# A change to a kernel

A Trainium2 kernel in raw Bass. Each change is traced through the code before it is run; then its result is given, and at the end why.

## The inputs

The reference program's inputs, by name, type and shape:

~~~text
L0_attn_hidden_states: float32 [2, 4096, 256]
L0_attn_Wq: float32 [256, 256]
L0_attn_Wk: float32 [256, 256]
L0_attn_Wv: float32 [256, 256]
L0_attn_Wo: float32 [256, 256]
L0_attn_norm_w: float32 [32]
L0_ffn_Wg: float32 [8, 256, 256]
L0_ffn_Wu: float32 [8, 256, 256]
L0_ffn_Wd: float32 [8, 256, 256]
L0_ffn_Wr: float32 [256, 8]
L0_ffn_temperature: float32 [1]
~~~

## The kernel

This version passes the check below. Parts that the changes do not touch are left out, as marked.

~~~python
import math
from contextlib import ExitStack
import concourse.bass as bass
from concourse import mybir
B, S, HID = 2, 4096, 256
H, D = 8, 32
E, INNER = 8, 256
P = 128
KT = HID // P
HG = H * D // P
HPG = H // HG
MT = INNER // P
ROWS = 256
BLOCKS = S // ROWS
TILES = B * ROWS // P
TOK = TILES * P
VA = D + 1
C = 64
PAIR = 2 * VA
LN_EPS = 1e-5
RMS_EPS = 1e-5
DENOM_EPS = 1.0
CENTER = 1.0 / math.e
LOWER = 0.5 - math.log(4.0 / 3.0)
UPPER = 0.5
TINY = 1e-8
STEPS = [
# ... lines 28 to 30 left out
    [],
    [("q", 1), ("kv", 1)],
    [("keep_x1",)],
    [("kt", 0), ("su", 0)],
    [],
    [("s", 0), ("kt", 1)],
    [],
    [("o", 0), ("su", 1)],
    [],
    [("norm_stats", 0), ("s", 1)],
    [("norm_apply", 0)],
    [("o", 1), ("ot", 0)],
    [("norm_stats", 1)],
    [("wo", 0)],
    [("norm_apply", 1), ("ln2_stats", 0)],
    [("ot", 1)],
    [("ln2_apply", 0)],
    [("wo", 1), ("ln2_add", 0), ("ln3_stats", 0)],
    [("ln2_stats", 1)],
    [("ln3_apply", 0), ("ln2_apply", 1)],
    [("ln2_add", 1), ("ln3_stats", 1)],
    [("ft", 0)],
    [("ln3_apply", 1)],
    [("ft", 1), ("ft_out", 0), ("ft_out", 1)],
    [],
]
FIRST_STEPS = [
# ... lines 58 to 66 left out
    [("o", 1), ("norm_apply", 0)],
    [("ot", 0), ("norm_stats", 1)],
    [("wo", 0)],
    [("norm_apply", 1), ("ln2_stats", 0)],
    [("ot", 1)],
    [("ln2_apply", 0)],
    [("wo", 1), ("ln2_add", 0), ("ln3_stats", 0)],
# ... lines 74 to 82 left out
FIRST_WARM = {("kv", 0): 4, ("s", 0): 1, ("kv", 1): 2, ("s", 1): 3, ("o", 1): 4, ("ot", 0): 4, ("wo", 0): 5, ("ot", 1): 5,
              ("wo", 1): 4, ("ft", 0): 10, ("ft", 1): 14}
ROUTER = ("r",)
def psum_steps(steps):
    return [s for after in steps for s in after
            if s[0] in ("xt", "q", "kv", "kt", "s", "o", "su", "ot", "wo", "ft")] + [ROUTER]
PSUM_STEPS, FIRST_PSUM_STEPS = psum_steps(STEPS), psum_steps(FIRST_STEPS)
N_PSUM = len(PSUM_STEPS)
def build_program(nc, x, wq_t, wkv_t, wo_t, norm_w, wg, wu, wd, wr, temperature, out):
    f32, f32r = mybir.dt.float32, mybir.dt.float32r
    ALU, ACT, AX = mybir.AluOpType, mybir.ActivationFunctionType, mybir.AxisListType
    ctx = ExitStack()
    with ctx:
        def sb(name, shape, dt=f32):
            return ctx.enter_context(nc.sbuf_tensor(name, shape, dt))
        def sem(name):
            return ctx.enter_context(nc.semaphore(name))
# ... lines 100 to 109 left out
        half_inv_t = sb("half_inv_t", [P, 1])
        xs = sb("xs", [P, TILES, HID])
        rows = sb("rows", [P, TILES, HID])
        xt_hi, xt_lo = sb("xt_hi", [P, KT, TOK], f32r), sb("xt_lo", [P, KT, TOK], f32r)
        q_t = sb("q_t", [P, HG, TOK])
        k_sb = sb("k_sb", [P, TILES, H * D])
        v_sb = sb("v_sb", [P, TILES, H, VA])
        kz = sb("kz", [P, HG, 2, 2 * P])
        shared = sb("shared", [P, TILES * HID])
        prob = rows[:, :, :].rearrange("p t n -> p (t n)").rearrange("p (r b n c) -> p r b n c", r=2, b=2, c=C)
        o_n = shared[:, :].rearrange("p (a b h d) -> p a b h d", a=2, b=2, h=H)
        fin = shared[:, :].rearrange("p (t n) -> p t n", t=TILES)
        state = sb("state", [P, B, 4, 2, HG * PAIR])
        o_sb0 = sb("o_sb0", [P, 2, H, VA])
        o_sq = sb("o_sq", [P, 2, H, VA])
        ot_hi, ot_lo = (xt[:, 0, :].rearrange("p (b n) -> p b n", b=B) for xt in (xt_hi, xt_lo))
# ... lines 126 to 130 left out
        NSTAGE = 6
# ... lines 132 to 138 left out
        rstd1, rstd2, rstd3, rstd4 = (sb(f"rstd{n}", [P, TILES]) for n in (1, 2, 3, 4))
        shift1, shift2, shift3, shift4 = (sb(f"shift{n}", [P, TILES]) for n in (1, 2, 3, 4))
        den2, ssq = sb("den2", [P, 2, H]), sb("ssq", [P, 2, H])
        rms_in, rms_f = sb("rms_in", [P, 2, H]), sb("rms_f", [P, 2, 2, H])
        ident = sb("ident", [P, P])
        causal = sb("causal", [P, 1, C])
        odd_even = sb("odd_even", [P, 2])
        before = sb("before", [P, 1, E, E])
        minus_half, minus_one = sb("minus_half", [P, 2, H]), sb("minus_one", [P, TILES])
        euler = sb("euler", [P, TILES, E])
        rz = sb("rz", [P, TILES, 2, E])
        logit, tanh, inh = (sb(n, [P, TILES, E]) for n in ("logit", "tanh", "inh"))
        off, neg_off, dist, zone, below = (sb(n, [P, TILES, E]) for n in ("off", "neg_off", "dist", "zone", "below"))
        expo, fallback, cube, rank = (sb(n, [P, TILES, E]) for n in ("expo", "fallback", "cube", "rank"))
        nearer, as_near = sb("nearer", [P, TILES, E, E]), sb("as_near", [P, TILES, E, E])
        diag = as_near[:, :, :, :].rearrange("p t a b -> p (t a b)")[:, 0:HPG * VA].rearrange("p (j v) -> p j v", j=HPG)
        kinds = sb("kinds", [P, 2, TILES, E])
        sums, guarded, chosen = (sb(n, [P, 2, TILES]) for n in ("sums", "guarded", "chosen"))
        route = sb("route", [P, TILES, E])
        def bank(name):
            return ctx.enter_context(nc.psum_tensor(name, [P, 512], f32))
        gate_ps = bank("gate_ps")
        up_ps = [bank(f"up_ps{m}") for m in range(MT)]
        down_ps = bank("down_ps")
        att_ps = ctx.enter_context(nc.psum_tensor("att_ps", [P, 4, 512], f32))
        def counter(name, per_block, before_first=0):
            return sem(name), per_block, before_first
        x_loaded = counter("x_loaded", 32)
        out_stored = counter("out_stored", 32, 32)
        att_done = counter("att_done", N_PSUM)
# ... lines 169 to 173 left out
        v_ready = counter("v_ready", 2)
        kz_ready = counter("kz_ready", 2)
        prob_ready = counter("prob_ready", 2)
        o_copied = counter("o_copied", 2)
        o_squared = counter("o_squared", 2)
        rms_in_ready = counter("rms_in_ready", 2)
        rms_ready = counter("rms_ready", 2)
        on_ready = counter("on_ready", 2)
        state_ready = counter("state_ready", 2)
        ot_hi_ready = counter("ot_hi_ready", 2)
        ot_ready = counter("ot_ready", 2)
        wo_copied = counter("wo_copied", 2)
        x1_ready = counter("x1_ready", 2)
# ... lines 187 to 195 left out
        logit_ready = counter("logit_ready", 1)
        tanh_ready = counter("tanh_ready", 1)
        dist_ready = counter("dist_ready", 1)
        fallback_ready = counter("fallback_ready", 1)
# ... lines 200 to 222 left out
        quarters_begun = sem("quarters_begun")
        dve_own, pool_own = sem("dve_own"), sem("pool_own")
        def reach(eng, count, block, k):
            s, per_block, first = count
            base, offset = block
            value = offset * per_block + k + first
            if isinstance(base, int):
                if base * per_block + value > first:
                    eng.wait_ge(s, base * per_block + value)
            else:
                eng.wait_ge(s, base * per_block + value)
        READ_OUT = {ROUTER: (rz_copied, 1)}
# ... lines 235 to 238 left out
        for p in range(2):
# ... lines 240 to 246 left out
            READ_OUT["ft", p] = (ft_ready, p + 1)
        def psum_order(a):
            return FIRST_PSUM_STEPS if isinstance(a[0], int) and a[0] + a[1] == 0 else PSUM_STEPS
        def number_of(step, a):
            return psum_order(a).index(step)
        def att_half(step, a):
            n = number_of(step, a) % 2
            columns = {"q": 512, "kv": 512, "s": 512, "su": B * HG * PAIR, "o": B * HPG * VA}.get(step[0], 256)
            return att_ps[:, 2 * n, :] if step[0] == "q" else att_ps[:, 2 * n:2 * n + 2, 0:columns]
        def is_last(f):
            return isinstance(f[0], int) and sum(f) == BLOCKS - 1
        def down_banks(f):
            return [down_ps[:, :]] + ([att_ps[:, n, :] for n in range(4)] if is_last(f) else [])
        def down_bank(e, p, f):
            banks = down_banks(f)
            return banks[(2 * e + p) % len(banks)]
        def down_is_read(eng, d, f):
            if d < 2:
                reach(eng, down_copied, f, d + 1)
            else:
                reach(eng, down_read, f, d - 1)
        UNITS = 3 * E
        def unit_src(u):
            return (wg, wu, wd)[u % 3][u // 3, :, :].rearrange("(k p) n -> p k n", p=P)
        def stage(u):
            n = (u + 4) % NSTAGE
            return n, late[:, 512 * n:512 * n + 512].rearrange("p (k n) -> p k n", k=2)
# ... lines 274 to 276 left out
        ATT_W = 3
        def rows_of(dram, b, row):
            return dram[b, bass.ds(row, ROWS), :].rearrange("(c p) n -> p c n", p=P)
        def halves(ap):
            return ap.rearrange("p (a n) -> p a n", a=2)
        def tiles_of(tensor, b):
            return tensor[:, b:TILES:B, :]
        def out_add(engine, eng, p, f):
            ts = slice(2 * p, 2 * p + 2)
            reach(eng, x1_copied, f, 1)
            reach(eng, fin_ready, f, p + 1)
            engine.tensor_tensor(x1_kept[:, ts, :], x1_kept[:, ts, :], fin[:, ts, :], ALU.add).then_inc(out_ready[0], 1)
        block_scope = ctx.enter_context(nc.Block())
        @block_scope.sync
        def _(sp):
            def load_x(row):
                for b in range(B):
                    sp.dma_start(tiles_of(xs, b), rows_of(x, b, row)).then_inc(x_loaded[0], 16)
            def store_out(block, row):
                for p in range(2):
                    reach(sp, out_ready, block, p + 1)
                    sp.dma_start(out[:, bass.ds(row + p * P, P), :].rearrange("b p n -> p b n"),
                                 x1_kept[:, 2 * p:2 * p + 2, :]).then_inc(out_stored[0], 16)
# ... lines 300 to 322 left out
        def _(pe):
            def products(dst, pairs, before_low=None):
                terms = [(lhs, r_hi) for lhs_parts, (r_hi, _) in pairs for lhs in lhs_parts]
                low_terms = [(l_hi, r_lo) for (l_hi, _), (_, r_lo) in pairs]
                for n, (lhs, rhs) in enumerate(terms + low_terms):
                    if n == len(terms) and before_low:
                        before_low()
                    last = nc.tensor.matmul(dst, lhs, rhs, start=n == 0, stop=n == len(terms + low_terms) - 1)
                return last
            def att_step(step, a):
                if step not in PSUM_STEPS:
                    return
                kind, dst, number = step[0], att_half(step, a), number_of(step, a)
# ... lines 336 to 369 left out
                elif kind == "s":
# ... lines 371 to 374 left out
                    for b in range(B):
                        for n in range(2 * HG):
                            g, j = divmod(n, 2)
                            for i in range(2):
                                for r in range(2):
                                    half, c = slice(64 * r, 64 * r + 64), b * P + C * i
                                    tok = 2 * p * P + c
                                    last = nc.tensor.matmul(dst[C * i:C * i + C, r, (4 * b + n) * C:(4 * b + n) * C + C],
                                                            kz[half, g, j, c:c + C], q_t[half, g, tok:tok + C],
                                                            start=True, stop=True)
                elif kind == "o":
                    p = step[1]
                    reach(pe, prob_ready, a, p + 1)
                    reach(pe, v_ready, a, p + 1)
                    reach(pe, state_ready, a, p + 1)
                    for b in range(B):
                        for i in range(2):
                            for g in range(HG):
                                tok = (2 * p + b) * P + C * i
                                nc.tensor.matmul(dst[C * g:C * g + C, i, b * HPG * VA:(b + 1) * HPG * VA],
                                                 q_t[:, g, tok:tok + C],
                                                 state[:, b, 2 * p + i, :, g * PAIR:g * PAIR + PAIR],
                                                 start=b == 0, stop=False)
                    for b in range(B):
                        for j in range(HPG):
                            for g in range(HG):
                                for i in range(2):
                                    chunk, c = slice(C * i, C * i + C), b * HPG * VA + j * VA
                                    last = nc.tensor.matmul(dst[C * g:C * g + C, i, c:c + VA],
                                                            prob[chunk, j // 2, b, 2 * g + j % 2, :],
                                                            v_sb[chunk, 2 * p + b, g * HPG + j, :],
                                                            start=False, stop=b == B - 1 and j == HPG - 1)
                elif kind == "su":
                    p = step[1]
                    if psum_order(a)[number - 2][0] != "kv":
# ... lines 410 to 440 left out
                elif kind == "r":
                    reach(pe, ft_ready, a, 2)
                    for t in range(TILES):
                        cols, ts = dst[:, 0, t * 2 * E:(t + 1) * 2 * E], slice(t * P, t * P + P)
                        for k in range(KT):
                            nc.tensor.matmul(cols, ft_hi[:, k, ts], wr_hl[:, k, :], start=k == 0, stop=False)
                            last = nc.tensor.matmul(cols, ft_lo[:, k, ts], wr_h0[:, k, :], start=False, stop=k == KT - 1)
                last.then_inc(att_done[0], 1)
            def up(e, m, f):
                c = slice(m * P, m * P + P)
                def into(dst, n):
                    return products(dst[:, :], [((w_hi[:, 3 * e + n, k, c], w_lo[:, 3 * e + n, k, c]),
                                                 (ft_hi[:, k, :], ft_lo[:, k, :])) for k in range(KT)],
                                    before_low=lambda: reach(pe, ft_ready, f, 2))
                reach(pe, ft_hi_ready, f, 2)
                reach(pe, silu_ready, f, 2 * e + m)
                into(gate_ps, 0).then_inc(gate_done[0], 1)
                reach(pe, h_ready, f, 2 * e + m - 1)
                into(up_ps[m], 1).then_inc(up_done[0], 1)
            def down(e, p, f):
                reach(pe, h_lo_ready, f, 2 * e + 2)
                earlier = 2 * e + p - len(down_banks(f))
                if earlier >= 0:
                    down_is_read(pe, earlier, f)
                elif earlier == -len(down_banks(f)):
                    reach(pe, down_read, f, 0)
                else:
                    reach(pe, rz_copied, f, 1)
                dst = down_bank(e, p, f)
                for t in range(2):
                    c = slice((2 * p + t) * P, (2 * p + t) * P + P)
                    last = products(dst[:, t * HID:t * HID + HID],
                                    [((h_hi[:, e % 2, m, c], h_lo[:, e % 2, m, c]),
                                      (w_hi[:, 3 * e + 2, m, :], w_lo[:, 3 * e + 2, m, :])) for m in range(MT)])
                last.then_inc(down_done[0], 1)
            def attention(n, a):
                for step in STEPS[n]:
                    att_step(step, a)
            def first_expert(a, f):
                attention(0, a)
                for m in range(MT):
                    up(1, m, f)
                    if m > 0:
                        attention(2 * m, a)
                    down(0, m, f)
                    attention(2 * m + 1, a)
            def rest(a, f):
                for e in range(2, E):
                    for m in range(MT):
                        up(e, m, f)
                        attention(4 * e - 4 + 2 * m, a)
                        down(e - 1, m, f)
                        attention(4 * e - 3 + 2 * m, a)
                up(0, 0, a)
                att_step(ROUTER, a)
                down(E - 1, 0, f)
                up(0, 1, a)
                down(E - 1, 1, f)
            def warm(count):
                for _ in range(count):
                    nc.tensor.matmul(gate_ps[:, 0:P], ident[:, :], ident[:, :], start=True, stop=True)
            pe.wait_ge(const_ready, 1)
            warm(14)
            for n, steps in enumerate(FIRST_STEPS):
# ... lines 505 to 535 left out
        def _(act):
            def copy(dst, src):
                return nc.scalar.activation(dst, src, ACT.Copy)
            def ln_apply(n, k, a, dst, src, tiles, shift, rstd):
                reach(act, rstd_ready[n - 1], a, k)
                for t in tiles:
                    last = nc.scalar.activation(dst[:, t, :], src[:, t, :], ACT.Identity, bias=shift[:, t:t + 1],
                                                scale=rstd[:, t:t + 1])
                return last
            def normalise_x(a):
                for t in range(TILES):
                    ln_apply(1, 1, a, rows, xs, [t], shift1, rstd1).then_inc(xn_ready[0], 1)
            def normalise_out(p, f):
                ln_apply(4, p + 1, f, fin, fin, range(2 * p, 2 * p + 2), shift4, rstd4).then_inc(fin_ready[0], 1)
            def att_step(step, a):
                kind = step[0]
                if step in PSUM_STEPS and kind not in ("s", "su", "ft"):
                    reach(act, att_done, a, number_of(step, a) + 1)
                    src = att_half(step, a)
                if kind == "xt":
                    copy(halves(xt_hi[:, step[1], :]), src).then_inc(xt_hi_ready[0], 1)
                elif kind == "q":
                    copy(q_t[:, step[1], :], src).then_inc(q_ready[0], 1)
                elif kind == "kv":
                    ts = slice(2 * step[1], 2 * step[1] + 2)
                    copy(k_sb[:, ts, :], src[:, :, 0:HID]).then_inc(k_ready[0], 1)
                    copy(v_sb[:, ts, :, 0:D], src[:, :, HID:2 * HID].rearrange("p b (h d) -> p b h d", h=H))\
                        .then_inc(v_ready[0], 1)
                elif kind == "kt":
                    for j in range(2):
                        last = nc.scalar.activation(kz[:, :, j, :], src, ACT.Copy, scale=odd_even[:, j:j + 1])
                    last.then_inc(kz_ready[0], 1)
                elif kind == "o":
                    p = step[1]
                    reach(act, on_ready, a, p - 1)
                    for i in range(2):
                        last = copy(o_sb[p][:, :, i * HPG:i * HPG + HPG, :],
                                    src[:, i, :].rearrange("p (b j v) -> p b j v", b=B, j=HPG))
                    last.then_inc(o_copied[0], 1)
                    reach(act, rms_in_ready, a, p)
                    reach(act, o_copied, a, p + 1)
                    nc.scalar.activation(o_sq[:, :, :, :], o_sb[p], ACT.Square).then_inc(o_squared[0], 1)
                elif kind == "ot":
                    copy(ot_hi, src).then_inc(ot_hi_ready[0], 1)
                elif kind == "wo":
                    p = step[1]
                    copy(rows[:, 2 * p:2 * p + 2, :], src)\
                        .then_inc(wo_copied[0], 1)
                elif kind == "ft_out":
                    p = step[1]
                    reach(act, att_done, a, number_of(("ft", p), a) + 1)
                    reach(act, up_done, a, 0)
                    copy(ft_hi[:, :, p * 2 * P:(p + 1) * 2 * P], att_half(("ft", p), a))\
                        .then_inc(ft_hi_ready[0], 1)
                elif kind == "ln2_apply":
                    p = step[1]
                    ln_apply(2, p + 1, a, rows, rows, range(2 * p, 2 * p + 2), shift2, rstd2).then_inc(ln2_applied[0], 1)
                elif kind == "ln3_apply":
                    p = step[1]
                    ln_apply(3, p + 1, a, rows, x1, range(2 * p, 2 * p + 2), shift3, rstd3).then_inc(x1n_ready[0], 1)
                elif kind == "r":
                    reach(act, logit_ready, a, 0)
                    copy(rz[:, :, :, :], src[:, 0, 0:TILES * 2 * E].rearrange("p (t a e) -> p t a e", t=TILES, a=2))\
                        .then_inc(rz_copied[0], 1)
            def router_tanh(a):
                reach(act, logit_ready, a, 1)
                reach(act, dist_ready, a, 0)
                nc.scalar.activation(tanh[:, :, :], logit[:, :, :], ACT.Tanh, scale=half_inv_t[:, 0:1])\
                    .then_inc(tanh_ready[0], 1)
            def keep_x1(f):
                reach(act, x1_ready, f, 2)
                reach(act, out_stored, f, 0)
                copy(x1_kept[:, :, :], x1[:, :, :]).then_inc(x1_copied[0], 1)
            def silu(e, m, f):
                reach(act, gate_done, f, 2 * e + m + 1)
                reach(act, h_lo_ready, f, 2 * e + m - 1)
                nc.scalar.activation(h_f[:, m, :], gate_ps[:, :], ACT.Silu).then_inc(silu_ready[0], 1)
            def copy_down(p, f):
                reach(act, down_read, f, 0)
                reach(act, down_done, f, p + 1)
                copy(acc[:, 2 * p:2 * p + 2, :], halves(down_bank(0, p, f))).then_inc(down_copied[0], 1)
            def high(e, m, f):
                reach(act, h_ready, f, 2 * e + m + 1)
                reach(act, down_done, f, 2 * e - 2)
                copy(h_hi[:, e % 2, m, :], h_f[:, m, :]).then_inc(h_hi_ready[0], 1)
            def attention(n, a, f=None):
                for step in STEPS[n]:
                    if step[0] == "keep_x1":
                        if f is not None:
                            keep_x1(f)
                    else:
                        att_step(step, a)
            def high_of_unit(u):
                n, raw = stage(u)
                act.wait_ge(stage_loaded[n], 16 * ((u // NSTAGE) + 1))
                copy(w_hi[:, u, :, :], raw).then_inc(w_hi_ready, 1)
            def first_expert(a, f, done):
# ... lines 633 to 710 left out
        def _(dve):
            def settle(ins):
                ins.then_inc(dve_own, 1)
                dve.wait_ge(dve_own, 1).then_inc(dve_own, -1)
            def low(dst, src, high_part):
                return nc.vector.tensor_tensor(dst, src, high_part.bitcast(f32), ALU.subtract)
            def ln_stats(n, src, tiles, bn, mv):
                for t in tiles:
                    last = nc.vector.bn_stats(bn[:, t, :], src[:, t, :])
                settle(last)
                for t in tiles:
                    last = nc.vector.bn_aggr(mv[:, t, :], bn[:, t, :])
                last.then_inc(moments_ready[n - 1][0], 1)
            def x_stats(a):
                reach(dve, x_loaded, a, 32)
                ln_stats(1, xs, range(TILES), bn1, mv1)
            def att_step(step, a):
                kind = step[0]
                if kind == "xt":
                    k = step[1]
                    reach(dve, xt_hi_ready, a, k + 1)
                    low(halves(xt_lo[:, k, :]), att_half(step, a), halves(xt_hi[:, k, :])).then_inc(xt_ready[0], 1)
                elif kind == "s":
                    reach(dve, att_done, a, number_of(step, a) + 1)
                    each = [P, 2, 4 * HG, C]
                    nc.vector.tensor_tensor(prob[:, :, :, :, :].rearrange("p r b n c -> p r (b n) c"),
                                            att_half(step, a).rearrange("p r (n c) -> p r n c", c=C),
                                            causal[:, :, :].unsqueeze(1).broadcast_to(each), ALU.mult)\
                        .then_inc(prob_ready[0], 1)
                elif kind == "su":
                    n = 2 * step[1]
                    reach(dve, att_done, a, number_of(step, a) + 1)
                    for i in range(2):
                        added = att_half(step, a)[:, i, :].rearrange("p (b g y v) -> p b g y v", b=B, g=HG, y=2)
                        for j in range(HPG):
                            x, y = divmod(j, 2)
                            rows_j = slice(D * j, D * j + D)
                            before_i, after_i = (state[rows_j, :, m % 4, x, :].rearrange("p b (g y v) -> p b g y v", g=HG, y=2)
                                                 [:, :, :, y, :] for m in (n + i, n + i + 1))
                            last = nc.vector.tensor_tensor(after_i, before_i, added[rows_j, :, :, y, :], ALU.add)
                        if i == 0:
                            settle(last)
                    last.then_inc(state_ready[0], 1)
                elif kind == "norm_stats":
                    p = step[1]
                    reach(dve, o_squared, a, p + 1)
                    nc.vector.tensor_scalar(den2[:, :, :], o_sq[:, :, :, D], DENOM_EPS ** 2, RMS_EPS, ALU.max, ALU.mult)
                    settle(nc.vector.tensor_reduce(ssq[:, :, :], o_sq[:, :, :, 0:D], AX.X, ALU.add))
                    nc.vector.scalar_tensor_tensor(rms_in[:, :, :], ssq[:, :, :], 1.0 / D, den2[:, :, :], ALU.mult, ALU.add)\
                        .then_inc(rms_in_ready[0], 1)
                elif kind == "norm_apply":
                    p = step[1]
# ... lines 763 to 766 left out
                elif kind == "ot":
                    p = step[1]
                    reach(dve, ot_hi_ready, a, p + 1)
                    low(ot_lo, att_half(step, a), ot_hi).then_inc(ot_ready[0], 1)
                elif kind == "ln2_stats":
                    p = step[1]
                    reach(dve, wo_copied, a, p + 1)
                    ln_stats(2, rows, range(2 * p, 2 * p + 2), bn2, mv2)
                elif kind == "ln2_add":
# ... lines 776 to 778 left out
                    reach(dve, x1_copied, a, 0)
                    nc.vector.tensor_tensor(x1[:, ts, :], rows[:, ts, :], xs[:, ts, :], ALU.add).then_inc(x1_ready[0], 1)
                elif kind == "ln3_stats":
                    p = step[1]
# ... lines 783 to 790 left out
            def hidden(e, m, f):
                reach(dve, silu_ready, f, 2 * e + m + 1)
                reach(dve, up_done, f, 2 * e + m + 1)
                nc.vector.tensor_tensor(h_f[:, m, :], h_f[:, m, :], up_ps[m][:, :], ALU.mult).then_inc(h_ready[0], 1)
            def low_hidden(e, m, f):
                reach(dve, h_hi_ready, f, 2 * e + m + 1)
                low(h_lo[:, e % 2, m, :], h_f[:, m, :], h_hi[:, e % 2, m, :]).then_inc(h_lo_ready[0], 1)
            def scale_first(p, f):
                reach(dve, route_ready, f, 1)
                reach(dve, down_copied, f, p + 1)
                for t in range(2 * p, 2 * p + 2):
                    last = nc.vector.tensor_scalar(acc[:, t, :], acc[:, t, :], route[:, t, 0:1], None, ALU.mult)
                last.then_inc(acc_scaled[0], 1)
            def add_down(e, p, f):
                if e == 1:
                    reach(dve, acc_scaled, f, p + 1)
                if e == E - 1 and is_last(f):
                    reach(dve, down_read, f, 2 * (e - 2) + p + 1)
                reach(dve, down_done, f, 2 * e + p + 1)
                for n in range(2):
                    t, src = 2 * p + n, down_bank(e, p, f)[:, n * HID:(n + 1) * HID]
                    dst = fin if e == E - 1 else acc
                    last = nc.vector.scalar_tensor_tensor(dst[:, t, :], src, route[:, t, e:e + 1], acc[:, t, :],
                                                          ALU.mult, ALU.add)
                last.then_inc(down_read[0], 1)
            def out_stats(p, f):
                reach(dve, down_read, f, 2 * (E - 2) + p + 1)
                ln_stats(4, fin, range(2 * p, 2 * p + 2), bn4, mv4)
            def route_rank(a):
                shape = [P, TILES, E, E]
                mine, other = (dist[:, :, :].unsqueeze(n).broadcast_to(shape) for n in (3, 2))
                reach(dve, dist_ready, a, 1)
                nc.vector.tensor_tensor(nearer[:, :, :, :], other, mine, ALU.is_lt)
                settle(nc.vector.tensor_tensor(as_near[:, :, :, :], other, mine, ALU.is_equal))
                settle(nc.vector.tensor_tensor(as_near[:, :, :, :], as_near[:, :, :, :],
                                               before[:, :, :, :].broadcast_to(shape), ALU.mult))
                settle(nc.vector.tensor_tensor(nearer[:, :, :, :], nearer[:, :, :, :], as_near[:, :, :, :], ALU.add))
                nc.vector.tensor_reduce(rank[:, :, :], nearer[:, :, :, :], AX.X, ALU.add).then_inc(rank_ready[0], 1)
# ... lines 829 to 846 left out
            def attention(n, a):
                for step in STEPS[n]:
                    att_step(step, a)
            LAG = 2
            def low_of_unit(u):
                dve.wait_ge(w_hi_ready, ATT_W + u + 1)
                low(w_lo[:, u, :, :], stage(u)[1], w_hi[:, u, :, :]).then_inc(w_ready, 1)
# ... lines 854 to 944 left out
        def _(pool):
            def settle(ins):
                ins.then_inc(pool_own, 1)
                pool.wait_ge(pool_own, 1).then_inc(pool_own, -1)
            def inverse_root(n, k, tiles, a, mv, var, rstd, shift):
                reach(pool, moments_ready[n - 1], a, k)
                nc.gpsimd.tensor_tensor(shift[:, tiles], mv[:, tiles, 0], minus_one[:, tiles], ALU.mult)
                settle(nc.gpsimd.tensor_scalar(var[:, tiles], mv[:, tiles, 1], LN_EPS, None, ALU.add))
                settle(nc.gpsimd.tensor_tensor(rstd[:, tiles], var[:, tiles], minus_half[:, 0, tiles], ALU.pow))
                nc.gpsimd.tensor_tensor(shift[:, tiles], shift[:, tiles], rstd[:, tiles], ALU.mult)\
                    .then_inc(rstd_ready[n - 1][0], 1)
            def x_root(a):
                inverse_root(1, 1, slice(0, TILES), a, mv1, var1, rstd1, shift1)
            def out_root(f):
                for p in range(2):
                    inverse_root(4, p + 1, slice(2 * p, 2 * p + 2), f, mv4, var4, rstd4, shift4)
            def att_step(step, a):
                kind = step[0]
                if kind == "ln2_stats":
                    p = step[1]
                    inverse_root(2, p + 1, slice(2 * p, 2 * p + 2), a, mv2, var2, rstd2, shift2)
                elif kind == "ln3_stats":
                    p = step[1]
                    inverse_root(3, p + 1, slice(2 * p, 2 * p + 2), a, mv3, var3, rstd3, shift3)
                elif kind == "norm_stats":
                    p = step[1]
                    reach(pool, rms_in_ready, a, p + 1)
                    nc.gpsimd.tensor_tensor(rms_f[:, p, :, :], rms_in[:, :, :], minus_half[:, :, :], ALU.pow)\
                        .then_inc(rms_ready[0], 1)
            def router_logit(a):
                reach(pool, rz_copied, a, 1)
                nc.gpsimd.tensor_tensor(logit[:, :, :], rz[:, :, 0, :], rz[:, :, 1, :], ALU.add).then_inc(logit_ready[0], 1)
            def routing(a):
                reach(pool, tanh_ready, a, 1)
                settle(nc.gpsimd.tensor_tensor(inh[:, :, :], tanh[:, :, :],
                                               minus_one[:, :].unsqueeze(2).broadcast_to([P, TILES, E]), ALU.subtract))
                settle(nc.gpsimd.tensor_scalar(inh[:, :, :], inh[:, :, :], 0.5, None, ALU.mult))
                settle(nc.gpsimd.tensor_scalar(off[:, :, :], inh[:, :, :], CENTER, None, ALU.subtract))
                nc.gpsimd.tensor_scalar(neg_off[:, :, :], off[:, :, :], -1.0, 0.0, ALU.mult, ALU.max)
                settle(nc.gpsimd.tensor_scalar(off[:, :, :], off[:, :, :], 0.0, None, ALU.max))
                reach(pool, route_ready, a, 0)
                nc.gpsimd.tensor_tensor(dist[:, :, :], off[:, :, :], neg_off[:, :, :], ALU.add).then_inc(dist_ready[0], 1)
                nc.gpsimd.tensor_scalar(below[:, :, :], inh[:, :, :], UPPER, None, ALU.is_le)
                settle(nc.gpsimd.tensor_scalar(zone[:, :, :], inh[:, :, :], LOWER, None, ALU.is_ge))
                nc.gpsimd.tensor_tensor(zone[:, :, :], zone[:, :, :], below[:, :, :], ALU.mult)
                settle(nc.gpsimd.tensor_scalar(expo[:, :, :], dist[:, :, :], -1.0 / 0.3, None, ALU.mult))
                nc.gpsimd.tensor_tensor(fallback[:, :, :], euler[:, :, :], expo[:, :, :], ALU.pow)\
                    .then_inc(fallback_ready[0], 1)
            def attention(n, a):
                for step in STEPS[n]:
                    att_step(step, a)
# ... lines 996 to 1012 left out
            settle(nc.gpsimd.affine_select(out=diag[:, :, :], in_=diag[:, :, :], compare_op=ALU.is_ge, fill=0.0,
                                           base=D - 1, pattern=[[D, HPG], [0, VA]], channel_multiplier=-1))
            nc.gpsimd.tensor_tensor(odd_even[:, :], diag[:, 0:2, 0], diag[:, 2:4, 0], ALU.add).then_inc(const_ready, 1)
            x_root((0, 0))
            for steps in FIRST_STEPS:
# ... lines 1018 to 1043 left out
def kernel(L0_attn_hidden_states, L0_attn_Wq, L0_attn_Wk, L0_attn_Wv, L0_attn_Wo, L0_attn_norm_w,
# ... lines 1045 to 1049 left out
    layouts = {
# ... lines 1051 to 1054 left out
        "norm_w": np.tile(L0_attn_norm_w, H).reshape(HG, P).T,
# ... lines 1056 to 1063 left out
    for name, a in layouts.items():
        a = np.ascontiguousarray(a)
        arrays[f"in_{name}"] = a
        args.append(nc.dram_tensor(f"in_{name}", a.shape, _mybir.dt.from_np(a.dtype), kind="ExternalInput").ap())
    args.append(nc.dram_tensor("out_rows", (B, S, HID), _mybir.dt.float32, kind="ExternalOutput").ap())
# ... lines 1069 to 1072 left out
~~~

## The check

Each version is built for the chip and then run in the instruction-level simulator with its race detector on. The run must end, and the outputs must be finite and agree with the reference within bounds. A version can fail by a data race, a semaphore race, a deadlock, NaN or inf, wrong values, a read of memory that it has not written, or a refusal by the build. The simulator fills memory that was never written with NaN and refuses most reads of bytes that still belong to an earlier tile.

## Change 1, to the kernel above

~~~diff
--- before.py
+++ after.py
@@ -31,27 +31,27 @@
     [],
     [("q", 1), ("kv", 1)],
     [("keep_x1",)],
-    [("kt", 0), ("su", 0)],
+    [("kt", 0), ("kt", 1)],
     [],
-    [("s", 0), ("kt", 1)],
+    [("su", 0), ("su", 1)],
     [],
-    [("o", 0), ("su", 1)],
+    [("s", 0), ("s", 1)],
     [],
-    [("norm_stats", 0), ("s", 1)],
+    [("o", 0), ("o", 1)],
+    [("norm_stats", 0)],
+    [("norm_stats", 1)],
     [("norm_apply", 0)],
-    [("o", 1), ("ot", 0)],
-    [("norm_stats", 1)],
-    [("wo", 0)],
-    [("norm_apply", 1), ("ln2_stats", 0)],
-    [("ot", 1)],
-    [("ln2_apply", 0)],
-    [("wo", 1), ("ln2_add", 0), ("ln3_stats", 0)],
-    [("ln2_stats", 1)],
-    [("ln3_apply", 0), ("ln2_apply", 1)],
-    [("ln2_add", 1), ("ln3_stats", 1)],
-    [("ft", 0)],
+    [("ot", 0)],
+    [("norm_apply", 1)],
+    [("wo", 0), ("ot", 1)],
+    [("ln2_stats", 0)],
+    [("wo", 1), ("ln2_apply", 0)],
+    [("ln2_add", 0), ("ln3_stats", 0), ("ln2_stats", 1)],
+    [("ln2_apply", 1)],
+    [("ln2_add", 1), ("ln3_stats", 1), ("ln3_apply", 0)],
+    [],
     [("ln3_apply", 1)],
-    [("ft", 1), ("ft_out", 0), ("ft_out", 1)],
+    [("ft", 0), ("ft", 1), ("ft_out", 0), ("ft_out", 1)],
     [],
 ]
 FIRST_STEPS = [
@@ -114,12 +114,13 @@
         q_t = sb("q_t", [P, HG, TOK])
         k_sb = sb("k_sb", [P, TILES, H * D])
         v_sb = sb("v_sb", [P, TILES, H, VA])
-        kz = sb("kz", [P, HG, 2, 2 * P])
+        kz = sb("kz", [P, 2, HG, 2, 2 * P])
         shared = sb("shared", [P, TILES * HID])
-        prob = rows[:, :, :].rearrange("p t n -> p (t n)").rearrange("p (r b n c) -> p r b n c", r=2, b=2, c=C)
+        probs = [flat.rearrange("p (r b n c) -> p r b n c", r=2, b=2, c=C)
+                 for flat in (rows[:, :, :].rearrange("p t n -> p (t n)"), shared[:, :])]
         o_n = shared[:, :].rearrange("p (a b h d) -> p a b h d", a=2, b=2, h=H)
         fin = shared[:, :].rearrange("p (t n) -> p t n", t=TILES)
-        state = sb("state", [P, B, 4, 2, HG * PAIR])
+        state = sb("state", [P, B, 4, HG, PAIR])
         o_sb0 = sb("o_sb0", [P, 2, H, VA])
         o_sq = sb("o_sq", [P, 2, H, VA])
         ot_hi, ot_lo = (xt[:, 0, :].rearrange("p (b n) -> p b n", b=B) for xt in (xt_hi, xt_lo))
@@ -139,7 +140,7 @@
         rstd1, rstd2, rstd3, rstd4 = (sb(f"rstd{n}", [P, TILES]) for n in (1, 2, 3, 4))
         shift1, shift2, shift3, shift4 = (sb(f"shift{n}", [P, TILES]) for n in (1, 2, 3, 4))
         den2, ssq = sb("den2", [P, 2, H]), sb("ssq", [P, 2, H])
-        rms_in, rms_f = sb("rms_in", [P, 2, H]), sb("rms_f", [P, 2, 2, H])
+        rms_in, rms_f = sb("rms_in", [P, 2, 2, H]), sb("rms_f", [P, 2, 2, H])
         ident = sb("ident", [P, P])
         causal = sb("causal", [P, 1, C])
         odd_even = sb("odd_even", [P, 2])
@@ -174,6 +175,7 @@
         v_ready = counter("v_ready", 2)
         kz_ready = counter("kz_ready", 2)
         prob_ready = counter("prob_ready", 2)
+        o_own_done = counter("o_own_done", 2)
         o_copied = counter("o_copied", 2)
         o_squared = counter("o_squared", 2)
         rms_in_ready = counter("rms_in_ready", 2)
@@ -253,6 +255,8 @@
             n = number_of(step, a) % 2
             columns = {"q": 512, "kv": 512, "s": 512, "su": B * HG * PAIR, "o": B * HPG * VA}.get(step[0], 256)
             return att_ps[:, 2 * n, :] if step[0] == "q" else att_ps[:, 2 * n:2 * n + 2, 0:columns]
+        def prob_of(p, a):
+            return probs[0 if psum_order(a) is FIRST_PSUM_STEPS else p]
         def is_last(f):
             return isinstance(f[0], int) and sum(f) == BLOCKS - 1
         def down_banks(f):
@@ -329,6 +333,35 @@
                         before_low()
                     last = nc.tensor.matmul(dst, lhs, rhs, start=n == 0, stop=n == len(terms + low_terms) - 1)
                 return last
+            def with_state(p, dst, b, x, i):
+                half, tok, c = slice(64 * x, 64 * x + 64), (2 * p + b) * P + C * i, b * HPG * VA + x * PAIR
+                for g in range(HG):
+                    last = nc.tensor.matmul(dst[C * g:C * g + C, i, c:c + PAIR], q_t[half, g, tok:tok + C],
+                                            state[half, b, 2 * p + i, g, :], start=b == 0 and x == i, stop=b == B - 1 and x != i)
+                return last
+            def o_own(p, dst, a):
+                for b in range(B):
+                    for x in range(2):
+                        with_state(p, dst, b, x, x)
+                for b in range(B):
+                    for j in range(HPG):
+                        for g in range(HG):
+                            for i in range(2):
+                                chunk, c = slice(C * i, C * i + C), b * HPG * VA + j * VA
+                                last = nc.tensor.matmul(dst[C * g:C * g + C, i, c:c + VA],
+                                                        prob_of(p, a)[chunk, j // 2, b, 2 * g + j % 2, :],
+                                                        v_sb[chunk, 2 * p + b, g * HPG + j, :], start=False, stop=False)
+                return last
+            def o_other(p, dst, a):
+                reach(pe, o_own_done, a, p + 1)
+                pe.sem_inc(quarters_begun, 1)
+                for b in range(B):
+                    for x in range(2):
+                        last = with_state(p, dst, b, x, 1 - x)
+                return last
+            def warm(count):
+                for _ in range(count):
+                    nc.tensor.matmul(gate_ps[:, 0:P], ident[:, :], ident[:, :], start=True, stop=True)
             def att_step(step, a):
                 if step not in PSUM_STEPS:
                     return
@@ -380,30 +413,23 @@
                                     half, c = slice(64 * r, 64 * r + 64), b * P + C * i
                                     tok = 2 * p * P + c
                                     last = nc.tensor.matmul(dst[C * i:C * i + C, r, (4 * b + n) * C:(4 * b + n) * C + C],
-                                                            kz[half, g, j, c:c + C], q_t[half, g, tok:tok + C],
+                                                            kz[half, p, g, j, c:c + C], q_t[half, g, tok:tok + C],
                                                             start=True, stop=True)
                 elif kind == "o":
                     p = step[1]
                     reach(pe, prob_ready, a, p + 1)
                     reach(pe, v_ready, a, p + 1)
                     reach(pe, state_ready, a, p + 1)
-                    for b in range(B):
-                        for i in range(2):
-                            for g in range(HG):
-                                tok = (2 * p + b) * P + C * i
-                                nc.tensor.matmul(dst[C * g:C * g + C, i, b * HPG * VA:(b + 1) * HPG * VA],
-                                                 q_t[:, g, tok:tok + C],
-                                                 state[:, b, 2 * p + i, :, g * PAIR:g * PAIR + PAIR],
-                                                 start=b == 0, stop=False)
-                    for b in range(B):
-                        for j in range(HPG):
-                            for g in range(HG):
-                                for i in range(2):
-                                    chunk, c = slice(C * i, C * i + C), b * HPG * VA + j * VA
-                                    last = nc.tensor.matmul(dst[C * g:C * g + C, i, c:c + VA],
-                                                            prob[chunk, j // 2, b, 2 * g + j % 2, :],
-                                                            v_sb[chunk, 2 * p + b, g * HPG + j, :],
-                                                            start=False, stop=b == B - 1 and j == HPG - 1)
+                    pe.sem_inc(quarters_begun, 1)
+                    o_own(p, dst, a).then_inc(o_own_done[0], 1)
+                    if psum_order(a) is FIRST_PSUM_STEPS:
+                        warm(1)
+                        last = o_other(p, dst, a)
+                    elif p == 0:
+                        return
+                    else:
+                        o_other(0, att_half(("o", 0), a), a).then_inc(att_done[0], 1)
+                        last = o_other(1, dst, a)
                 elif kind == "su":
                     p = step[1]
                     if psum_order(a)[number - 2][0] != "kv":
@@ -496,9 +522,6 @@
                 down(E - 1, 0, f)
                 up(0, 1, a)
                 down(E - 1, 1, f)
-            def warm(count):
-                for _ in range(count):
-                    nc.tensor.matmul(gate_ps[:, 0:P], ident[:, :], ident[:, :], start=True, stop=True)
             pe.wait_ge(const_ready, 1)
             warm(14)
             for n, steps in enumerate(FIRST_STEPS):
@@ -563,7 +586,7 @@
                         .then_inc(v_ready[0], 1)
                 elif kind == "kt":
                     for j in range(2):
-                        last = nc.scalar.activation(kz[:, :, j, :], src, ACT.Copy, scale=odd_even[:, j:j + 1])
+                        last = nc.scalar.activation(kz[:, step[1], :, j, :], src, ACT.Copy, scale=odd_even[:, j:j + 1])
                     last.then_inc(kz_ready[0], 1)
                 elif kind == "o":
                     p = step[1]
@@ -733,7 +756,7 @@
                 elif kind == "s":
                     reach(dve, att_done, a, number_of(step, a) + 1)
                     each = [P, 2, 4 * HG, C]
-                    nc.vector.tensor_tensor(prob[:, :, :, :, :].rearrange("p r b n c -> p r (b n) c"),
+                    nc.vector.tensor_tensor(prob_of(step[1], a).rearrange("p r b n c -> p r (b n) c"),
                                             att_half(step, a).rearrange("p r (n c) -> p r n c", c=C),
                                             causal[:, :, :].unsqueeze(1).broadcast_to(each), ALU.mult)\
                         .then_inc(prob_ready[0], 1)
@@ -745,8 +768,7 @@
                         for j in range(HPG):
                             x, y = divmod(j, 2)
                             rows_j = slice(D * j, D * j + D)
-                            before_i, after_i = (state[rows_j, :, m % 4, x, :].rearrange("p b (g y v) -> p b g y v", g=HG, y=2)
-                                                 [:, :, :, y, :] for m in (n + i, n + i + 1))
+                            before_i, after_i = (state[rows_j, :, m % 4, :, y * VA:(y + 1) * VA] for m in (n + i, n + i + 1))
                             last = nc.vector.tensor_tensor(after_i, before_i, added[rows_j, :, :, y, :], ALU.add)
                         if i == 0:
                             settle(last)
@@ -756,7 +778,7 @@
                     reach(dve, o_squared, a, p + 1)
                     nc.vector.tensor_scalar(den2[:, :, :], o_sq[:, :, :, D], DENOM_EPS ** 2, RMS_EPS, ALU.max, ALU.mult)
                     settle(nc.vector.tensor_reduce(ssq[:, :, :], o_sq[:, :, :, 0:D], AX.X, ALU.add))
-                    nc.vector.scalar_tensor_tensor(rms_in[:, :, :], ssq[:, :, :], 1.0 / D, den2[:, :, :], ALU.mult, ALU.add)\
+                    nc.vector.scalar_tensor_tensor(rms_in[:, p, :, :], ssq[:, :, :], 1.0 / D, den2[:, :, :], ALU.mult, ALU.add)\
                         .then_inc(rms_in_ready[0], 1)
                 elif kind == "norm_apply":
                     p = step[1]
@@ -969,7 +991,7 @@
                 elif kind == "norm_stats":
                     p = step[1]
                     reach(pool, rms_in_ready, a, p + 1)
-                    nc.gpsimd.tensor_tensor(rms_f[:, p, :, :], rms_in[:, :, :], minus_half[:, :, :], ALU.pow)\
+                    nc.gpsimd.tensor_tensor(rms_f[:, p, :, :], rms_in[:, p, :, :], minus_half[:, :, :], ALU.pow)\
                         .then_inc(rms_ready[0], 1)
             def router_logit(a):
                 reach(pool, rz_copied, a, 1)
~~~

### Trace

1. Hunks in order.
   - STEPS: reordered from ("kt", 0) on. The order becomes kt0 kt1, su0 su1, s0 s1, o0 o1, then the norm, ot, wo, ln and ft steps. FIRST_STEPS is untouched.
   - Buffers: `kz` gains a p index; `probs` is `rows` plus `shared`; `state` goes from `[P,B,4,2,HG*PAIR]` to `[P,B,4,HG,PAIR]`; `rms_in` gains p.
   - Semaphore `o_own_done`, and helper `prob_of`.
   - PE: `with_state`, `o_own`, `o_other`; `warm` moved up; `s` reads `kz[half, p, ...]`; `o` is split into two phases.
   - ACT `kt`, DVE `s`, `su`, `norm_stats` and Pool `norm_stats` follow the new shapes.

2. Does the step table keep its length? Lines 28 to 30 hold three entries, so `kt` sits at index 6. New table: 6 kt0 kt1, 8 su0 su1, 10 s0 s1, 12 o0 o1, 13 and 14 norm_stats, 15 na0, 16 ot0, 17 na1, 18 wo0 ot1, 20 wo1, 26 ft, 27 empty. `attention(4 * e - 3 + 2 * m, a)` at e=7, m=1 gives 27, so 28 entries suffice. The PSUM step set is the same, so N_PSUM is unchanged.

3. Space per partition. `kz`: 1024 to 2048 floats, +4096 B. `state`: 2112 to 1056 floats, -4224 B. `rms_in`: 16 to 32 floats, +64 B. The net is -64 B, so nothing grows.

4. `kz`: ACT writes `kz[:, step[1], :, j, :]` for j=0,1, which is [P, 2, 256] from a [P, 2, 256] source. PE `s` reads `kz[half, p, g, j, c:c + C]` with c up to 192. All of it is written by kt0 and kt1 before the corresponding `s`, under the same p. The next block's kt0 follows s0 on PE by many steps and ACT waits for its `att_done`. Closed.

5. PSUM accumulation in `o`. Does `start=b == 0 and x == i` leave stale columns? with_state(b=0,x=0,i=0) clears the bits of bank 0 for the two quadrants of each g; x=1,i=1 does so for bank 1. The Trainium skill states that a first_mm clears bits over the whole 2 KiB bank on the written quadrants. Later columns therefore overwrite first: the prob products cover j=0..3 at j*33 for both b, and `o_other` adds to columns x*66..x*66+65 afterwards. No column is added to stale data.

6. Row tiles. In `o_own` the state products read rows 64x and write bank x; the prob products read `chunk` i and write bank i. One row tile goes to one bank. In `o_other`, row tile x writes bank 1-x, after `reach(pe, o_own_done, a, p + 1)`. The increment hangs on the last matmul of `o_own`, and the skill's tensor engine page states that matmuls complete in program order. The crossing is ordered.

7. `att_done` count: o0 returns early without incrementing; o1 issues `o_other(0, ...).then_inc(att_done[0], 1)` and then the common `last.then_inc`. Both steps are in entry 12, so o0 and o1 keep their numbers in order. The first block's `warm(1)` writes `gate_ps` before any gate product has been issued there. Fine.

8. `shared` as prob for p=1. Can s1 overwrite `fin` of an earlier block? s1 on DVE waits for PE s1, which needs kt1 from ACT at entry 6, after `keep_x1` at entry 5 with `reach(act, out_stored, f, 0)`, and the stored rows come after the add that read `fin`. The call that passes f is left out (first_expert, rest). `norm_apply` 0 later overwrites `shared`, but DVE has by then passed norm_stats 1, which waits on o_squared 2 and so on PE's o1. Closed as far as printed.

9. `state` layout. DVE writes rows_j = 32j..32j+31 at columns y*33. Matmul half x reads 64 rows and 66 columns, so the blocks off the diagonal must be zero. The initial fill is left out; the rank is still five. j=2 gives rows 64..95, x=1, y=0, matching `half` for x=1.

10. State slots under the new order. DVE `su`: `n = 2 * step[1]`, and the slots are `m % 4 for m in (n + i, n + i + 1)`.
   - su0: i=0 reads 0, writes 1; i=1 reads 1, writes 2.
   - su1: i=0 reads 2, writes 3; i=1 reads 3, writes 4 % 4 = 0.
   - PE o0 reads `state[half, b, 2 * p + i, g, :]`, slots 0 and 1; o1 reads 2 and 3.

   Does o0 still see slot 0 as it was before the block? In the old table o0 stood at entry 10 in front of su1, `[("o", 0), ("su", 1)]`. DVE's su1 waited for su1's `att_done`, which PE gave after o0 had read slot 0. In the new table su1 is at entry 8 and o0 at entry 12. No slot was added: the declaration still says 4.

11. Can o0 still get in before su1's write? o0 waits `reach(pe, prob_ready, a, p + 1)`, given by DVE's s0 at entry 10. DVE executes su1 at entry 8, ahead of s0 in its strict FIFO queue. The write to slot 0 thus precedes o0's read on every schedule. Since the two are separated this way, the clobber looks deterministic rather than a race.

12. Effect, block a=1. On entry slot 0 holds the state of block 0. su1 replaces it with the state after all four chunks of block 1. o0's products with i=0 then use q of chunk 0 against a state that includes chunk 0 itself and the three later chunks, on top of the causal prob product. Chunk 0 (64 of every 256 rows, both batches) is wrong in each later block. o0 with i=1 reads slot 1, which su0 formed correctly. The next block's su0 starts from the correct slot 0, so nothing diverges; values stay finite. In early blocks the added 256 positions rival all the history, so the error is large in numerator and denominator, and passes on through wo, the norms and the router.

13. First block: FIRST_STEPS is unchanged, partly left out, so its order of o0 and su1 is that of the passing kernel.

14. ACT's o1 now sits in the same entry as o0: `reach(act, rms_in_ready, a, p)` for p=1 waits for DVE's norm_stats 0 at entry 13, while ACT is at 12. If DVE needs an ACT result issued after entry 12 before it reaches 13, both would hang. The interleaving in ACT's and DVE's `rest` is left out, so this remains a possibility only.

15. `rms_in[:, p]` is written by DVE and read by Pool under the same p, with `rms_in_ready` p+1. Closed.

16. Weighing. The slot 0 overwrite follows from printed lines on every schedule: `m % 4` with su1 ahead of o0. The hang in step 14 would come earlier but hangs on unseen lines. The forecast is finite wrong values from the second block on.

Verdict before the run: it gives wrong values (chance of passing: 4 in 100).

### Result

The version failed with a data race.

~~~text
RaceCondition: Single-core race (core 0)
READ(state) without proper synchronization with prior op WRITE(state) which is DVE instruction #145, but this READ is only synchronized with DVE instructions through #144.
Prior Instruction I-3874 : DVE TensorTensor out=[dt.float32@state_set+264:[[1056, 32], [528, 2], [66, 2], [1, 33]]] in=[dt.float32@state_set+132:[[1056, 32], [528, 2], [66, 2], [1, 33]], dt.float32@att_ps_set+512:[[2048, 32], [66, 4], [1, 33]]] op=AluOpType.add 
Current Instruction I-3881 : DVE TensorTensor wait:S[att_done]>=R[DVE_tmp_3878] out=[dt.float32@state_set+396:[[1056, 32], [528, 2], [66, 2], [1, 33]]] in=[dt.float32@state_set+264:[[1056, 32], [528, 2], [66, 2], [1, 33]], dt.float32@att_ps_set+1024:[[2048, 32], [66, 4], [1, 33]]] op=AluOpType.add 
~~~

## Trying a fix

DVE's su1 add with i=0 (I-3881) reads slot 2, offset 264 = 2*132, which su0's i=1 add (I-3874, #145) wrote. `settle` covers only i=0, and the second `last` only raises `state_ready`. The old table had PE's o0 wait for that before su1; the line `[("su", 0), ("su", 1)]` removes the detour. A wait for `state_ready` in `su` supplies it. Behind it stands steps 10 and 11's overwrite of slot 0: the fifth state needs a place, without new space, until o1 is done. `diag`, 4*33 floats in `as_near`, holds the rows' own columns; norm_stats 1 can copy them back. Step 14's ACT wait is likely a deadlock, so the second Square moves after norm_stats 0.

~~~diff
--- before.py
+++ after.py
@@ -40,6 +40,6 @@
     [("o", 0), ("o", 1)],
     [("norm_stats", 0)],
-    [("norm_stats", 1)],
-    [("norm_apply", 0)],
+    [("square", 1)],
+    [("norm_stats", 1), ("norm_apply", 0)],
     [("ot", 0)],
     [("norm_apply", 1)],
@@ -571,4 +571,8 @@
             def normalise_out(p, f):
                 ln_apply(4, p + 1, f, fin, fin, range(2 * p, 2 * p + 2), shift4, rstd4).then_inc(fin_ready[0], 1)
+            def square_out(p, a):
+                reach(act, rms_in_ready, a, p)
+                reach(act, o_copied, a, p + 1)
+                nc.scalar.activation(o_sq[:, :, :, :], o_sb[p], ACT.Square).then_inc(o_squared[0], 1)
             def att_step(step, a):
                 kind = step[0]
@@ -596,7 +600,8 @@
                                     src[:, i, :].rearrange("p (b j v) -> p b j v", b=B, j=HPG))
                     last.then_inc(o_copied[0], 1)
-                    reach(act, rms_in_ready, a, p)
-                    reach(act, o_copied, a, p + 1)
-                    nc.scalar.activation(o_sq[:, :, :, :], o_sb[p], ACT.Square).then_inc(o_squared[0], 1)
+                    if p == 0 or psum_order(a) is FIRST_PSUM_STEPS:
+                        square_out(p, a)
+                elif kind == "square":
+                    square_out(step[1], a)
                 elif kind == "ot":
                     copy(ot_hi, src).then_inc(ot_hi_ready[0], 1)
@@ -764,4 +769,5 @@
                     n = 2 * step[1]
                     reach(dve, att_done, a, number_of(step, a) + 1)
+                    reach(dve, state_ready, a, step[1])
                     for i in range(2):
                         added = att_half(step, a)[:, i, :].rearrange("p (b g y v) -> p b g y v", b=B, g=HG, y=2)
@@ -769,5 +775,7 @@
                             x, y = divmod(j, 2)
                             rows_j = slice(D * j, D * j + D)
-                            before_i, after_i = (state[rows_j, :, m % 4, :, y * VA:(y + 1) * VA] for m in (n + i, n + i + 1))
+                            before_i, after_i = (state[rows_j, :, m, :, y * VA:(y + 1) * VA] if m < 4 else
+                                                 diag[rows_j, :, :].rearrange("p (b g) v -> p b g v", b=B)
+                                                 for m in (n + i, n + i + 1))
                             last = nc.vector.tensor_tensor(after_i, before_i, added[rows_j, :, :, y, :], ALU.add)
                         if i == 0:
@@ -777,4 +785,9 @@
                     p = step[1]
                     reach(dve, o_squared, a, p + 1)
+                    if p == 1:
+                        for j in range(HPG):
+                            y, rows_j = j % 2, slice(D * j, D * j + D)
+                            nc.vector.tensor_copy(state[rows_j, :, 0, :, y * VA:(y + 1) * VA],
+                                                  diag[rows_j, :, :].rearrange("p (b g) v -> p b g v", b=B))
                     nc.vector.tensor_scalar(den2[:, :, :], o_sq[:, :, :, D], DENOM_EPS ** 2, RMS_EPS, ALU.max, ALU.mult)
                     settle(nc.vector.tensor_reduce(ssq[:, :, :], o_sq[:, :, :, 0:D], AX.X, ALU.add))
~~~

The new wait orders slot 2, and slot 0 now changes only after `o_squared` 2, hence after o1's reads; the `settle` that follows covers the copies. Before su1, PE passed down(1, 1), which needs add_down(1, 0) and so likely a finished `route_rank`, leaving `as_near` idle. No space is added. Left-out uses of `as_near` and the interleaving of ACT and DVE remain the risks; a pass is somewhat more likely than not. Chance of passing: 62 in 100.

The patched version passed the check.

The pass bears out that the waits and places added suffice together; it was not run on a chip. For the check the patch cures the reported fault, at the price of a later second Square and `norm_stats` 1 and four more DVE copies. The `diag` carry and the moved Square were not tested alone: that `as_near` is idle, and that step 14 would hang, rest partly on left-out lines.

## Why change 1 failed

The deciding rule comes from the message: for the check, issue order alone does not put one engine's read after its own earlier write. PE's `state_ready` wait before `su` 1's matmuls had protected the pair.

The second fault's rule: a slot may be reused only after its last reader, and two chunk updates per tile pair, all made before `o` 0, need five states. `m % 4` had four.

The Trainium skill's Vector page agrees that a same-engine read needs a wait, but measured that one intervening DVE op removes the stale read. Three adds separate each same-j pair, so by that page the reported pair likely spares the chip (not run).

On a chip. Only the checker objects to this; by the code and the pages no harm to the result on a chip follows (not run).

The trace in hindsight. The gap opens in step 10, whose list of slots holds. It listed "i=1 reads 1, writes 2" and "su1: i=0 reads 2" side by side, yet asked only about slot 0. Step 11's order for slot 0 stands, but it too asked nothing about DVE's own read of slot 2. The printed `if i == 0: settle(last)` shows that the kernel does not rely on queue order for a same-engine read.

Step 16 therefore ranked wrong values first, although the race is met before `o` 0 reads slot 0.

The slot 0 overwrite of steps 10 to 12 follows from `m % 4` and the order; its effect was not run alone. The patched version lacks it: `diag` takes the fifth state, and `norm_stats` 1 copies it to slot 0 after `o` 1.

Step 14's possible hang was not run either. The patched version moves that wait to `("square", 1)`, one entry after `("norm_stats", 0)`.

To carry over. When a schedule change takes steps away from between two dependent steps of one engine, list the waits of the steps that used to stand between them, on other engines too. Then check that the reader still waits, directly or through a chain, for the writer's completion.
